# Token stage: combine-weight transposes over four PSUM banks, with the fp16 high half and part of the fp32 copy moved to the scalar engine

A Trainium2 kernel in raw Bass, reviewed for correctness before it was run.

## The reference

~~~python
import numpy as np
import jax
import jax.numpy as jnp
def _softmax(x, axis=-1):
    return jax.nn.softmax(x, axis=axis)
def _gelu(x):
    return jax.nn.gelu(x, approximate=True)
def _silu(x):
    return jax.nn.silu(x)
def _sigmoid(x):
    return jax.nn.sigmoid(x)
def _layernorm(x, axis=-1, eps=1e-05):
    m = jnp.mean(x, axis=axis, keepdims=True)
    v = jnp.var(x, axis=axis, keepdims=True)
    return (x - m) / jnp.sqrt(v + eps)
def _scatter_add(tgt, idx, src, axis=0):
    return tgt.at[idx].add(src)
def _segment_sum(src, seg, n):
    return jax.ops.segment_sum(src, seg, n)
kernel_name = 'mk_early_fusion_d1_tok_img256_r4_ef3f9c'
def setup_inputs(seed: int=0):
    np.random.seed(seed)
    _w = jnp.asarray
    def _rec_inputs():
        import jax
        import jax.numpy as jnp
        _rk = jax.random.key(seed)
        x = -0.000928989 + 1.00043 * jax.random.normal(jax.random.fold_in(_rk, 1), (64, 64, 64, 1), jnp.float32)
        txt = 0.142909 + 0.418953 * jax.random.normal(jax.random.fold_in(_rk, 2), (64, 32, 64), jnp.float32)
        return (x, txt)
    x, txt = _rec_inputs()
    def _L0_tok_setup():
        import jax, jax.numpy as jnp
        import numpy as np
        B, S, D_A, D_V, D_U, L, M1, M2 = (16, 64, 3, 32, 1, 4, 12, 12)
        MID = 4 * D_U
        def conv1x1(x, w, b):
            return jnp.einsum('bixy,oi->boxy', x, w) + b[None, :, None, None]
        def fourier_layer(x, fw_i):
            Bm, C, M, N = x.shape
            x_ft = jnp.fft.rfft2(x, s=(M, N), norm='ortho')
            w_lo = fw_i[0, ..., 0] + 1j * fw_i[0, ..., 1]
            w_hi = fw_i[1, ..., 0] + 1j * fw_i[1, ..., 1]
            lo = jnp.einsum('bixy,ioxy->boxy', x_ft[:, :, :M1, :M2], w_lo)
            hi = jnp.einsum('bixy,ioxy->boxy', x_ft[:, :, -M1:, :M2], w_hi)
            out_ft = jnp.zeros(x_ft.shape, dtype=x_ft.dtype)
            out_ft = out_ft.at[:, :, :M1, :M2].set(lo)
            out_ft = out_ft.at[:, :, -M1:, :M2].set(hi)
            return jnp.fft.irfft2(out_ft, s=(M, N), norm='ortho')
        def make_grid(b, sx, sy):
            gx = jnp.broadcast_to(jnp.linspace(0.0, 1.0, sx)[None, :, None], (b, sx, sy))
            gy = jnp.broadcast_to(jnp.linspace(0.0, 1.0, sy)[None, None, :], (b, sx, sy))
            return jnp.stack([gx, gy], axis=-1)
        key = jax.random.key(seed)
        ks = jax.random.split(key, 12)
        sc_v = 1.0 / np.sqrt(D_V)
        inp = {'x': jax.random.normal(ks[0], (B, S, S, D_A - 2), dtype=jnp.float32), 'p_w': jax.random.normal(ks[1], (D_V, D_A), dtype=jnp.float32) / np.sqrt(D_A), 'p_b': jnp.zeros((D_V,), dtype=jnp.float32), 'fw': jax.random.normal(ks[2], (L, 2, D_V, D_V, M1, M2, 2), dtype=jnp.float32) * sc_v, 'w1_w': jax.random.normal(ks[3], (L, D_V, D_V), dtype=jnp.float32) * sc_v, 'w1_b': jnp.zeros((L, D_V), dtype=jnp.float32), 'w2_w': jax.random.normal(ks[4], (L, D_V, D_V), dtype=jnp.float32) * sc_v, 'w2_b': jnp.zeros((L, D_V), dtype=jnp.float32), 'q1_w': jax.random.normal(ks[5], (MID, D_V), dtype=jnp.float32) * sc_v, 'q1_b': jnp.zeros((MID,), dtype=jnp.float32), 'q2_w': jax.random.normal(ks[6], (D_U, MID), dtype=jnp.float32) / np.sqrt(MID), 'q2_b': jnp.zeros((D_U,), dtype=jnp.float32)}
        return inp
    _L0_tok_all = _L0_tok_setup()
    _L0_tok_in = {k: v for k, v in _L0_tok_all.items() if k in ('p_w', 'p_b', 'fw', 'w1_w', 'w1_b', 'w2_w', 'w2_b', 'q1_w', 'q1_b', 'q2_w', 'q2_b')}
    del _L0_tok_all
    def _L0_attn_setup():
        import jax, jax.numpy as jnp
        import numpy as np
        TEMPERATURE = 1.0
        W_BLEND = 0.8
        EPS = 1e-12
        def _l2norm(x):
            n = jnp.sqrt(jnp.sum(x * x, axis=-1, keepdims=True))
            return x / jnp.maximum(n, EPS)
        key = jax.random.key(seed)
        feats = jax.random.normal(key, (4, 512, 64), dtype=jnp.float32)
        return {'feats': feats}
    _L0_attn_all = _L0_attn_setup()
    _L0_attn_in = {k: v for k, v in _L0_attn_all.items() if k in ()}
    del _L0_attn_all
    def _L0_ffn_setup():
        import jax, jax.numpy as jnp
        import numpy as np
        D_MODEL = 64
        EXPERT_DIM = 128
        NUM_EXPERTS = 8
        TOP_K = 2
        SEQ_LEN = 512
        BATCH = 2
        key = jax.random.key(seed)
        ks = jax.random.split(key, 8)
        s = 0.02
        x = jax.random.normal(ks[0], (SEQ_LEN, BATCH, D_MODEL), dtype=jnp.float32)
        Wg = jax.random.normal(ks[1], (D_MODEL, NUM_EXPERTS), dtype=jnp.float32) * s
        bg = jax.random.normal(ks[2], (NUM_EXPERTS,), dtype=jnp.float32) * s
        bias = jnp.zeros((NUM_EXPERTS,), dtype=jnp.float32)
        W1 = jax.random.normal(ks[3], (NUM_EXPERTS, D_MODEL, EXPERT_DIM), dtype=jnp.float32) * s
        b1 = jax.random.normal(ks[4], (NUM_EXPERTS, EXPERT_DIM), dtype=jnp.float32) * s
        W2 = jax.random.normal(ks[5], (NUM_EXPERTS, EXPERT_DIM, D_MODEL), dtype=jnp.float32) * s
        b2 = jax.random.normal(ks[6], (NUM_EXPERTS, D_MODEL), dtype=jnp.float32) * s
        return {'x': x, 'Wg': Wg, 'bg': bg, 'bias': bias, 'W1': W1, 'b1': b1, 'W2': W2, 'b2': b2}
    _L0_ffn_all = _L0_ffn_setup()
    _L0_ffn_in = {k: v for k, v in _L0_ffn_all.items() if k in ('Wg', 'bg', 'bias', 'W1', 'b1', 'W2', 'b2')}
    del _L0_ffn_all
    return {'x': x, 'txt': txt, 'L0_tok_p_w': _L0_tok_in['p_w'], 'L0_tok_p_b': _L0_tok_in['p_b'], 'L0_tok_fw': _L0_tok_in['fw'], 'L0_tok_w1_w': _L0_tok_in['w1_w'], 'L0_tok_w1_b': _L0_tok_in['w1_b'], 'L0_tok_w2_w': _L0_tok_in['w2_w'], 'L0_tok_w2_b': _L0_tok_in['w2_b'], 'L0_tok_q1_w': _L0_tok_in['q1_w'], 'L0_tok_q1_b': _L0_tok_in['q1_b'], 'L0_tok_q2_w': _L0_tok_in['q2_w'], 'L0_tok_q2_b': _L0_tok_in['q2_b'], 'L0_ffn_Wg': _L0_ffn_in['Wg'], 'L0_ffn_bg': _L0_ffn_in['bg'], 'L0_ffn_bias': _L0_ffn_in['bias'], 'L0_ffn_W1': _L0_ffn_in['W1'], 'L0_ffn_b1': _L0_ffn_in['b1'], 'L0_ffn_W2': _L0_ffn_in['W2'], 'L0_ffn_b2': _L0_ffn_in['b2']}
def reference(x, txt, L0_tok_p_w, L0_tok_p_b, L0_tok_fw, L0_tok_w1_w, L0_tok_w1_b, L0_tok_w2_w, L0_tok_w2_b, L0_tok_q1_w, L0_tok_q1_b, L0_tok_q2_w, L0_tok_q2_b, L0_ffn_Wg, L0_ffn_bg, L0_ffn_bias, L0_ffn_W1, L0_ffn_b1, L0_ffn_W2, L0_ffn_b2):
    import jax
    import jax.numpy as jnp
    def _L0_tok_ref(x, p_w, p_b, fw, w1_w, w1_b, w2_w, w2_b, q1_w, q1_b, q2_w, q2_b):
        import jax, jax.numpy as jnp
        import numpy as np
        B, S, D_A, D_V, D_U, L, M1, M2 = (16, 64, 3, 32, 1, 4, 12, 12)
        MID = 4 * D_U
        def conv1x1(x, w, b):
            return jnp.einsum('bixy,oi->boxy', x, w) + b[None, :, None, None]
        def fourier_layer(x, fw_i):
            Bm, C, M, N = x.shape
            x_ft = jnp.fft.rfft2(x, s=(M, N), norm='ortho')
            w_lo = fw_i[0, ..., 0] + 1j * fw_i[0, ..., 1]
            w_hi = fw_i[1, ..., 0] + 1j * fw_i[1, ..., 1]
            lo = jnp.einsum('bixy,ioxy->boxy', x_ft[:, :, :M1, :M2], w_lo)
            hi = jnp.einsum('bixy,ioxy->boxy', x_ft[:, :, -M1:, :M2], w_hi)
            out_ft = jnp.zeros(x_ft.shape, dtype=x_ft.dtype)
            out_ft = out_ft.at[:, :, :M1, :M2].set(lo)
            out_ft = out_ft.at[:, :, -M1:, :M2].set(hi)
            return jnp.fft.irfft2(out_ft, s=(M, N), norm='ortho')
        def make_grid(b, sx, sy):
            gx = jnp.broadcast_to(jnp.linspace(0.0, 1.0, sx)[None, :, None], (b, sx, sy))
            gy = jnp.broadcast_to(jnp.linspace(0.0, 1.0, sy)[None, None, :], (b, sx, sy))
            return jnp.stack([gx, gy], axis=-1)
        b, sx, sy = (x.shape[0], x.shape[1], x.shape[2])
        grid = make_grid(b, sx, sy)
        h = jnp.concatenate([x, grid], axis=-1)
        h = jnp.transpose(h, (0, 3, 1, 2))
        h = conv1x1(h, p_w, p_b)
        for i in range(L):
            x1 = fourier_layer(h, fw[i])
            x1 = jax.nn.relu(conv1x1(x1, w1_w[i], w1_b[i]))
            x1 = conv1x1(x1, w2_w[i], w2_b[i])
            h = h + x1
        h = conv1x1(h, q1_w, q1_b)
        h = jax.nn.relu(h)
        h = conv1x1(h, q2_w, q2_b)
        return jnp.squeeze(h)
    def _L0_attn_ref(feats):
        import jax, jax.numpy as jnp
        import numpy as np
        TEMPERATURE = 1.0
        W_BLEND = 0.8
        EPS = 1e-12
        def _l2norm(x):
            n = jnp.sqrt(jnp.sum(x * x, axis=-1, keepdims=True))
            return x / jnp.maximum(n, EPS)
        B, N, C = feats.shape
        f = _l2norm(feats.reshape(B * N, C))
        scores = jnp.matmul(f, f.T) / TEMPERATURE
        attn = jax.nn.softmax(scores, axis=-1)
        feats_att = jnp.matmul(attn, f)
        feats_fcm = f * W_BLEND + feats_att * (1.0 - W_BLEND)
        return _l2norm(feats_fcm.reshape(B, N, C))
    def _L0_ffn_ref(x, Wg, bg, bias, W1, b1, W2, b2):
        import jax, jax.numpy as jnp
        import numpy as np
        D_MODEL = 64
        EXPERT_DIM = 128
        NUM_EXPERTS = 8
        TOP_K = 2
        SEQ_LEN = 512
        BATCH = 2
        x_flat = x.reshape(-1, D_MODEL)
        gate_logits = x_flat @ Wg + bg + bias
        topk_vals, topk_idx = jax.lax.top_k(gate_logits, TOP_K)
        topk_w = jax.nn.softmax(topk_vals, axis=-1)
        combine = (jax.nn.one_hot(topk_idx, NUM_EXPERTS, dtype=x.dtype) * topk_w[..., None]).sum(axis=1)
        h = jax.nn.relu(jnp.einsum('td,edh->teh', x_flat, W1) + b1)
        y = jnp.einsum('teh,ehd->ted', h, W2) + b2
        out = jnp.einsum('ted,te->td', y, combine)
        return out.reshape(x.shape)
    h = _L0_tok_ref(x, L0_tok_p_w, L0_tok_p_b, L0_tok_fw, L0_tok_w1_w, L0_tok_w1_b, L0_tok_w2_w, L0_tok_w2_b, L0_tok_q1_w, L0_tok_q1_b, L0_tok_q2_w, L0_tok_q2_b)
    h = jnp.concatenate([h, txt], axis=1)
    h = h + _L0_attn_ref(_layernorm(h, axis=-1))
    h = h + _L0_ffn_ref(_layernorm(h, axis=-1), L0_ffn_Wg, L0_ffn_bg, L0_ffn_bias, L0_ffn_W1, L0_ffn_b1, L0_ffn_W2, L0_ffn_b2)
    return h
_drawn_inputs = setup_inputs
def setup_inputs(seed=0):
    import zlib
    import numpy as np
    out = dict(_drawn_inputs(seed))
    spreads = {'L0_tok_p_b': (0.0, 0.1),
     'L0_tok_w1_b': (0.0, 0.1),
     'L0_tok_w2_b': (0.0, 0.1),
     'L0_tok_q1_b': (0.0, 0.1),
     'L0_ffn_bias': (0.0, 0.268)}
    factors = {'L0_ffn_bg': 7.379, 'L0_ffn_b1': 8.0}
    for name, (base, spread) in spreads.items():
        noise = np.random.default_rng([zlib.crc32(name.encode()), seed]).standard_normal(out[name].shape)
        drawn = base * np.exp(spread * noise) if base else spread * noise
        out[name] = jnp.asarray(drawn.astype(out[name].dtype))
    for name, factor in factors.items():
        out[name] = (out[name] * factor).astype(out[name].dtype)
    return out
~~~

## The kernel before

This version passed the check below.

Parts that the change does not touch are left out, as marked.

~~~python
from contextlib import ExitStack
import numpy as np
import concourse.bass as bass
from concourse import mybir
ALU = mybir.AluOpType
ACT = mybir.ActivationFunctionType
AX = mybir.AxisListType
F32 = mybir.dt.float32
F16 = mybir.dt.float16
P = 128
B = 64
S = 64
C = 32
L = 4
MODES = 12
KX = 2 * MODES
MID = 4
OCT = 8
NOCT = C // OCT
N = OCT * B
XP = 16
CH = MODES * B
HC = CH // 2
TXT = 32
SEQ = S + TXT
D = 64
NT = 48
E = 8
HID = 128
# ... lines 30 to 94 left out
def operator_stage(nc, A, scratch, tokens_out):
    with ExitStack() as ctx:
        def sb(name, shape, dt=F32):
            return ctx.enter_context(nc.sbuf_tensor(name, shape, dt))
        def sem(name):
            return ctx.enter_context(nc.semaphore(name))
        TT = 5
# ... lines 102 to 143 left out
        ps = ctx.enter_context(nc.psum_tensor("ps", [P, 8, 512], F32))
# ... lines 145 to 156 left out
        ident, bmask = tab[:, T_ID:T_ID + P], tab[:, T_BM:T_BM + 16]
        scale, unscale = scl[:, 4:5], scl[:, 5:6]
        const_ld, zeroed, x_ld = sem("const_ld"), sem("zeroed"), sem("x_ld")
        sp_passed, pool_passed, pe_passed = sem("sp_passed"), sem("pool_passed"), sem("pe_passed")
# ... lines 161 to 178 left out
        NCONST = 9 + 4 * 3
# ... lines 180 to 209 left out
        A_STEPS = MODES // 2
        T_PARTS = ((0, 8), (8, 12), (12, 16))
        X_STEPS = {14: (0,), 15: (1, 2), 16: (3, 4), 17: (5,)}
        @block.sync
        def _(sp):
            prime(sp, *u_st)
            def const(dst, src):
                sp.dma_start(dst, src).then_inc(const_ld, 16)
            const(tab[:, :], A["table"][:, 0:T_SEL])
            sp.dma_start(xs, A["xt"]).then_inc(x_ld, 16)
# ... lines 220 to 260 left out
            def spectral(l, first):
                def w_load(c, q):
                    sp.dma_start(wch[:, q, :], A["fwt"][l, :, c, :]).then_inc(w_ld[q], 16)
                def rs_load(c, q):
                    for h in range(2):
                        for ri in range(2):
                            row, n = 64 * h + 32 * ri, (OCT if first else C)
                            src = r_d[0:n, KX * ri + MODES * h + c, :]
                            sp.dma_start(rs[row:row + n, q, :], src).then_inc(rs_ld[q], 16)
                def load(c, q, i):
                    if isinstance(c, int) and c < 4:
# ... lines 272 to 284 left out
            def octets(l, forward):
                def u_store(n, bt, src=None):
                    m = l * NOCT + n
                    wait_alone(sp, a_lo, m * MODES + 2 * bt + 2 + 1, sp_passed)
                    sp.dma_start(u_d[bass.ds(n * P, P), :, 2 * bt:2 * bt + 2, :],
                                 u[:, bt % 2, :, :, :] if src is None else src).then_inc(u_st[bt % 2], 16)
                def field_load(n, b, first):
                    m = l * NOCT + n
# ... lines 293 to 297 left out
                    for x2 in range(2):
                        for ri in range(2):
                            row, x0 = 48 * x2 + 24 * ri, n * P + S * ri + 32 * b + x2
                            src = u_d[bass.ds(x0, 16, 2), :, :, :].rearrange("x s y n -> (s y) x n")
                            dst = f16[row:row + 24, 8 * b:8 * b + 8, :, :].rearrange("p k g n -> p (k g) n")
                            sp.dma_start(dst, src).then_inc(ut_ld[b], 16)
                def main(n, more, after):
                    m = l * NOCT + n
# ... lines 306 to 358 left out
        def _(pool):
# ... lines 360 to 375 left out
            def octets(l, forward):
                def zt_load(n, stored=()):
                    wait_alone(pool, a_mm, (l * NOCT + n) * MODES + 1, pool_passed)
                    pool.dma_start(zt[48:49, 0, :], A["b1w"][bass.ds(l, 1), bass.ds(n * N, N)]).then_inc(zt_ld, 16)
                    for s in stored:
                        wait_alone(pool, s, l * 96 + 96, pool_passed)
                    src = z_d[:, :, bass.ds(n * OCT, OCT), :].rearrange("k (i g) o b -> g k i (o b)", g=2)
                    for g in range(2):
                        pool.dma_start(zt[64 * g:64 * g + 48, :, :], src[g]).then_inc(zt_ld, 16)
                zt_load(0, z_st[0] + z_st[1])
                with pool.Fori(1, NOCT) as n:
# ... lines 387 to 392 left out
        def forward_x_evac(on, m, j):
            eng = nc.scalar if on == 0 else nc.vector
            if j % 2 == on:
                eng.wait_ge(x_mm, m * 6 + j + 1)
                if register(m) or m > 0 or j >= 2:
                    for g in range(2):
                        eng.wait_ge(r_st[g][on], m * 48 + 16 * (j // 2))
                copy = nc.scalar.copy if on == 0 else nc.vector.tensor_copy
                copy(rr[:, on, :], ps_a[on]).then_inc(x_ev[on], 1)
        @block.scalar
        def _(act):
            prime(act, a_hi)
            def high_half(m, ky, q, to=None, banks=ps_a):
                act.wait_ge(a_mm, m * MODES + ky + 1 + 1)
                if to is None:
                    act.wait_ge(u_st[q // 2], m * 48 + ((ky - q) * 4 + 1))
                    to = u[:, q // 2, :, :, :]
                nc.scalar.activation(to[:, 0, q % 2, :], banks[ky % len(banks)], ACT.Copy, scale=scale).then_inc(a_hi, 1)
            def main(m, ob, forward, more, after):
                def step(k, q, i):
                    p = q % 2
                    if inside(k, 0, XP):
# ... lines 415 to 419 left out
                        for g in range(2):
                            if ob is None:
                                rc = by_octet(r[:, p, g, :])
                                nc.scalar.copy(rc[:, 0], xs[:, bass.ds(k * 2 + g, 1), :].rearrange(
                                    "p x (c b) -> p (x c) b", b=4))
                                nc.scalar.activation(rc[:, 1], rc[:, 3], ACT.Copy,
                                                     scale=tab[:, bass.ds(k * 2 + (T_GX + g), 1)]).then_inc(r_ok[g], 1)
                            else:
                                act.wait_ge(b_mm, (ob * XP + k) * 2 + g + 1 + 1)
                                nc.scalar.activation(by_octet(r[:, p, g, :]), octets_of(ps_b[p][g]), ACT.Relu,
                                                     scale=unscale).then_inc(r_ok[g], 1)
                    if forward and inside(k, 1, XP + 1):
                        act.wait_ge(y_mm, m * XP + k)
                        if isinstance(k, int) and k in (1, 5) and (register(m) or m > 0):
                            for stored in (t_st[0:1] if k == 1 else t_st[1:]):
                                act.wait_ge(stored, m * 64)
                        nc.scalar.copy(octets_of(half[:, k - 1, :]), by_octet(ps_f)).then_inc(y_ev, 1)
                    if more and isinstance(k, int) and k < A_STEPS:
                        for ky in (2 * k, 2 * k + 1):
# ... lines 439 to 449 left out
            def spectral(l, first):
                def step(c, q, i):
                    p = q % 2
                    if inside(c, 1, MODES + 1):
                        act.wait_ge(f_new, (l * MODES + c) * 2)
                        nc.scalar.copy(spec[:, c - 1, :], fst[:, 1 - p, :]).then_inc(f_cp, 1)
                        act.wait_ge(mix_mm, l * MODES + c)
                        if register(l, c) or c >= 3:
                            act.wait_ge(w1_mm, l * MODES + c - 2)
                        nc.scalar.copy(zc[:, 1 - p, :].rearrange("p (a n) -> p a n", a=2), ps_mix).then_inc(zc_ev, 1)
                    if inside(c, 0, MODES):
                        act.wait_ge(w_ld[q], l * 48 + ((c - q) * 4 + 16))
# ... lines 462 to 482 left out
        def _(dve):
# ... lines 484 to 507 left out
            for i in range(1 + L * NOCT):
                cols = wg[:, 0, 0:OCT] if i == 0 else wg[:, 1 + (i - 1) // NOCT, (i - 1) % NOCT * OCT:(i - 1) % NOCT * OCT + OCT]
                v.tensor_copy(wrep[:, P * i:P * i + P].rearrange("p (a o b) -> p a o b", a=4, b=4),
                              cols[:, None, :, None].broadcast_to([C, 4, OCT, 4]))
            v.tensor_copy(q1rep.rearrange("p (a o b) -> p a o b", a=4, b=4),
                          q1t[:, None, :, None].broadcast_to([C, 4, MID, 4])).then_inc(b_ok, 1)
# ... lines 514 to 524 left out
            def low_half(m, ky, q, to=None, banks=ps_a):
                dve.wait_ge(a_hi, m * MODES + ky + 1 + 1)
                to = u[:, q // 2, :, :, :] if to is None else to
                v.scalar_tensor_tensor(out=to[:, 1, q % 2, :], in0=banks[ky % len(banks)], scalar=scale,
                                       in1=to[:, 0, q % 2, :], op0=ALU.mult, op1=ALU.subtract).then_inc(a_lo, 1)
            def main(m, ob, forward, more, after):
# ... lines 531 to 561 left out
            def scale_of_layer(l):
# ... lines 563 to 576 left out
                then(v.tensor_scalar(unscale, scl[:, 3:4], 2.0 ** -24, None, ALU.mult))
                then(v.tensor_scalar(scale, scl[:, 6:7], 2.0 ** 14, None, ALU.mult))
                dve.sem_inc(scale_ok, 1)
            def spectral(l, first):
# ... lines 581 to 623 left out
            layers(dve, octets, spectral, epilogue)
        @block.tensor
        def _(pe):
            prime(pe, a_mm, b_mm)
            mm = nc.tensor.matmul
            pe.wait_ge(const_ld, 16 * NCONST)
            pe.wait_ge(b_ok, 7)
# ... lines 631 to 699 left out
            def spectral(l, first):
# ... lines 701 to 706 left out
                def step(c, q, i):
# ... lines 708 to 715 left out
                    if inside(c, 1, MODES + 1):
# ... lines 717 to 721 left out
                        for ky in range(MODES):
                            for h in range(2):
                                rows = slice(64 * h, 64 * h + 64)
                                last = mm(ps_mix[rows, ky // 6, B * (ky % 6):B * (ky % 6) + B],
                                          wch[rows, (q - 1) % 4, 64 * ky:64 * ky + 64], fst[rows, 1 - p, B * ky:B * ky + B],
# ... lines 727 to 736 left out
                pe.wait_ge(peak_ok, l * 7 + 2)
                nc.tensor.transpose(ps_a[0][0:1, 0:P], scl[:, 0:1], ident).then_inc(row_mm, 1)
                pe.wait_ge(one_ok, l + 1)
                mm(ps_a[1][:, 0:1], ones[:, :], scl[0:1, 1:2], start=True, stop=True).then_inc(all_mm, 1)
# ... lines 741 to 761 left out
def token_stage(nc, A, h_d, out):
    with ExitStack() as ctx:
        def sb(name, shape, dt=F32):
            return ctx.enter_context(nc.sbuf_tensor(name, shape, dt))
        def sem(name):
            return ctx.enter_context(nc.semaphore(name))
        NG = NT // 4
        HALVES = slice(0, NT // 2), slice(NT // 2, NT)
        NC = NT // 8
        SCALE = 256.0
        WSCALE = 1024.0
        tok = sb("tok", [P, NT, D])
        f = sb("f", [P, NT, D])
        att = sb("att", [P, NT, D])
        tmp = sb("tmp", [P, NT, D])
        z = att
        fhl = sb("fhl", [P, 3, NT, 2, D], F16)
        x = sb("x", [P, 3, NT * P], F16)
        zhl, zx = fhl[:, 0, :, :, :], x[:, 0, :]
        fj = sb("fj", [P, 2, D])
        e = sb("e", [P, 2, 1024])
        ot = sb("ot", [P, 512])
        rs = sb("rsum", [P, NT, NC])
        st = sb("st", [P, 8, NT])
        idt = sb("idt", [P, P])
        idh = sb("idh", [P, P], F16)
        self32 = sb("self32", [P, E * P])
        sel = sb("sel", [P, E * P], F16)
        w1 = sb("w1", [P, E, HID])
        w1h = sb("w1h", [P, 2, E, HID], F16)
        w2 = sb("w2", [P, E, D])
        wgt = sb("wgt", [P, E])
        wgh = sb("wgh", [P, 2, E], F16)
        wscl = sb("wscl", [P, 8])
        ones = sb("ones_tok", [1, P])
        b1 = sb("b1", [P, E])
        b2 = sb("b2", [P, 2, P])
        bgb = sb("bgb", [P, 2, E])
        order = sb("order", [P, E])
        lg = sb("lg", [P, NT, E])
        cw = sb("cw", [P, NT, E])
        pick = sb("pick", [P, 2, NT, E])
        wt32 = sb("wt32", [P, NT * P])
        wth = sb("wth", [P, NT * P], F16)
        wscale, wunscale = wscl[:, 5:6], wscl[:, 6:7]
        hb = e[:, :, :].rearrange("p a (b n) -> p a b n", b=2)
        hw = sb("hw", [P, 2, 2, 512])
        ps = ctx.enter_context(nc.psum_tensor("ps_tok", [P, 8, 512], F32))
        ld, small, chain, rooted = sem("ld"), sem("small"), sem("chain"), sem("rooted")
        sp_passed = sem("sp_passed_tok")
        to_root, root_ok = sem("to_root"), sem("root_ok")
        to_square, square_ok = sem("to_square"), sem("square_ok")
        peak_ok, row_mm, one_ok, all_mm, w1_ok = (sem(n) for n in (
            "wpeak_ok", "wrow_mm", "wone_ok", "wall_mm", "w1_ok"))
        idh_ok, split_ok = sem("idh_ok"), sem("split_ok")
        p_mm, p_ev = sem("p_mm"), [sem("p_ev0"), sem("p_ev1")]
        s_mm, exp_ok, fj_ok, pv_mm = (sem(n) for n in ("s_mm", "exp_ok", "fj_ok", "pv_mm"))
        ot_ok, ot_mm, att_ok = (sem(n) for n in ("ot_ok", "ot_mm", "att_ok"))
        zt_ok = [sem("zt_ok0"), sem("zt_ok1")]
        z_ok, zt_mm, lg_mm, cw_ok, wt_mm, wt_ok = (sem(n) for n in (
            "z_ok", "zt_mm", "lg_mm", "cw_ok", "wt_mm", "wt_ok"))
        h_mm, h_ok, wb_mm, hw_ok, y_mm, y_ok, yt_mm, o_ok, o_st = (sem(n) for n in (
            "th_mm", "th_ok", "wb_mm", "hw_ok", "ty_mm", "ty_ok", "yt_mm", "o_ok", "o_st"))
        N_LD, N_SMALL = 10, 11
        def prime(eng, *sems):
            for s in sems:
                eng.sem_inc(s, 1)
        block = ctx.enter_context(nc.Block())
        @block.sync
        def _(sp):
            tv = A["txt"].rearrange("b s d -> b (s d)")
            tf = tok[:, :, :].rearrange("p t d -> p (t d)")
            for b in range(4):
                sp.dma_start(tf[2 * b:2 * b + 121:8, :].rearrange("p (k n) -> p k n", k=12),
                             h_d[0:12, :, b, :].rearrange("k c n -> c k n")).then_inc(ld, 16)
                sp.dma_start(tf[2 * b + 1:2 * b + 122:8, 0:16 * D].rearrange("p (k n) -> p k n", k=4),
                             h_d[12:16, :, b, :].rearrange("k c n -> c k n")).then_inc(ld, 16)
            sp.dma_start(tf[1:P:2, 16 * D:], tv).then_inc(ld, 16)
            sp.dma_start(idt[:, :], A["table"][:, T_ID:T_ID + P]).then_inc(ld, 16)
            sp.wait_ge(rooted, 1)
            for dst, src in (
                    (self32[:, :], A["table"][:, T_SEL:T_END]),
                    (w1[0:64, :, :], A["ew1"].rearrange("e c h -> c e h")),
                    (w1[64:P, :, :], A["ew1"].rearrange("e c h -> c e h")),
                    (w2[:, :, :], A["ew2"].rearrange("e h c -> h e c")),
                    (wgt[0:64, :], A["wg"]), (wgt[64:P, :], A["wg"]),
                    (b1[:, :], A["eb1"]), (b2[0:E, 0, 0:D], A["eb2"]), (b2[0:E, 1, D:], A["eb2"]),
                    (bgb[:, 0, :], A["bg"]), (bgb[:, 1, :], A["bias"])):
                sp.dma_start(dst, src).then_inc(small, 16)
            ov = out.rearrange("b (r t) d -> (b r) (t d)", r=2)
            with sp.Fori(0, NC) as q:
                wait_alone(sp, o_ok, q + 1 + 1, sp_passed)
                sp.dma_start(ov[:, bass.ds(q * 8 * D, 8 * D)], tok[:, bass.ds(q * 8, 8), :].rearrange("p t d -> p (t d)")
                             ).then_inc(o_st, 16)
            sp.wait_ge(o_st, 16 * NC)
        @block.gpsimd
        def _(pool):
            g = nc.gpsimd
            g.memset(b2[:, :, :], 0.0)
            g.memset(wt32[:, :], 0.0)
            g.memset(wth[:, :], 0.0).then_inc(rooted, 1)
        def wide(col, n=D):
            return col[:, :, None].broadcast_to([P, col.shape[1], n])
        @block.vector
        def _(dve):
# ... lines 867 to 874 left out
            def root(ins):
                n_root[0] += 1
                ins.then_inc(to_root, 1)
            def center(src, dst, T):
                then(v.tensor_reduce(st[:, 0, T], src[:, T, :], AX.X, ALU.add))
                then(v.tensor_scalar(st[:, 0, T], st[:, 0, T], 1.0 / D, None, ALU.mult))
                v.tensor_tensor(dst[:, T, :], src[:, T, :], wide(st[:, 0, T]), ALU.subtract).then_inc(to_square, 1)
            n_square = [0]
            def squares(T):
# ... lines 884 to 889 left out
            dve.wait_ge(ld, 16 * N_LD)
            v.tensor_copy(idh[:, :], idt[:, :]).then_inc(idh_ok, 1)
            for T in HALVES:
                center(tok, f, T)
# ... lines 894 to 911 left out
            for i in range(E):
                v.memset(order[:, i:i + 1], float(E - i))
            with dve.Fori(NG // 4, NG // 2) as i:
                dve.wait_ge(p_mm, i * 2 + 2)
                v.tensor_copy(x[:, :, bass.ds(i * 1024 + 512, 512)], ps[:, 3:6, :]).then_inc(p_ev[1], 1)
# ... lines 917 to 963 left out
                dve.wait_ge(root_ok, 2 + half + 1)
                then(v.tensor_scalar(st[:, 4, T], st[:, 1, T], 1e-12, None, ALU.max))
                then(v.reciprocal(st[:, 5, T], st[:, 4, T]))
                then(v.tensor_tensor(att[:, T, :], att[:, T, :], wide(st[:, 5, T]), ALU.mult))
                then(v.tensor_tensor(tok[:, T, :], tok[:, T, :], att[:, T, :], ALU.add))
                center(tok, z, T)
            for T in HALVES:
                variance(T)
            for half, T in enumerate(HALVES):
                dve.wait_ge(root_ok, 4 + half + 1)
                then(v.reciprocal(st[:, 3, T], st[:, 2, T]))
                then(v.tensor_tensor(z[:, T, :], z[:, T, :], wide(st[:, 3, T]), ALU.mult))
                then(v.tensor_scalar(zhl[:, T, 0, :], z[:, T, :], SCALE, None, ALU.mult))
                v.scalar_tensor_tensor(out=zhl[:, T, 1, :], in0=z[:, T, :], scalar=SCALE, in1=zhl[:, T, 0, :],
                                       op0=ALU.mult, op1=ALU.subtract).then_inc(z_ok, 1)
            for i in range(NG // 2 + 1, NG, 2):
                dve.wait_ge(zt_mm, i + 1)
                v.tensor_copy(zx[:, 512 * i:512 * i + 512], ps[:, i % 2, :]).then_inc(zt_ok[1], 1)
            then(v.tensor_tensor(bgb[:, 0, :], bgb[:, 0, :], bgb[:, 1, :], ALU.add))
            dve.wait_ge(lg_mm, 1)
            then(v.scalar_tensor_tensor(out=lg[:, :, :], in0=ps[:, 2, 0:NT * E].rearrange("p (t e) -> p t e", e=E),
                                        scalar=wunscale, in1=bgb[:, 0:1, :].broadcast_to([P, NT, E]),
                                        op0=ALU.mult, op1=ALU.add))
            for n in range(2):
                top = st[:, 4 + n, :]
                then(v.tensor_reduce(top, lg[:, :, :], AX.X, ALU.max))
                then(v.tensor_tensor(pick[:, n, :, :], lg[:, :, :], wide(top, E), ALU.is_equal))
                then(v.tensor_tensor(pick[:, n, :, :], pick[:, n, :, :], order[:, None, :].broadcast_to([P, NT, E]),
                                     ALU.mult))
                then(v.tensor_reduce(st[:, 6, :], pick[:, n, :, :], AX.X, ALU.max))
                then(v.tensor_tensor(pick[:, n, :, :], pick[:, n, :, :], wide(st[:, 6, :], E), ALU.is_equal))
                if n == 0:
                    then(v.scalar_tensor_tensor(out=lg[:, :, :], in0=pick[:, 0, :, :], scalar=-3e38,
                                                in1=lg[:, :, :], op0=ALU.mult, op1=ALU.add))
            root(v.tensor_tensor(st[:, 6, :], st[:, 5, :], st[:, 4, :], ALU.subtract))
            dve.wait_ge(root_ok, n_root[0])
            then(v.tensor_scalar(st[:, 0, :], st[:, 6, :], 1.0, None, ALU.add))
            then(v.reciprocal(st[:, 1, :], st[:, 0, :]))
            then(v.tensor_tensor(st[:, 2, :], st[:, 1, :], st[:, 6, :], ALU.mult))
            then(v.tensor_tensor(cw[:, :, :], pick[:, 0, :, :], wide(st[:, 1, :], E), ALU.mult))
            then(v.tensor_tensor(lg[:, :, :], pick[:, 1, :, :], wide(st[:, 2, :], E), ALU.mult))
            v.tensor_tensor(cw[:, :, :], cw[:, :, :], lg[:, :, :], ALU.add).then_inc(cw_ok, 1)
            v.tensor_copy(sel[:, :], self32[:, :]).then_inc(cw_ok, 1)
            dve.wait_ge(rooted, 1)
            for i in range(NG):
                dve.wait_ge(wt_mm, i + 1)
                cols = slice(512 * i, 512 * i + 512)
                src = ps[0:E, 3 + i % 2, :]
                v.tensor_copy(wt32[0:E, cols], src)
                then(v.tensor_scalar(wth[0:E, cols], src, WSCALE, None, ALU.mult))
                v.scalar_tensor_tensor(out=wth[32:32 + E, cols], in0=src, scalar=WSCALE, in1=wth[0:E, cols],
                                       op0=ALU.mult, op1=ALU.subtract).then_inc(wt_ok, 1)
            with dve.Fori(0, NC) as q:
                for i in range(E):
                    for par in range(2):
                        dve.wait_ge(wb_mm, q * (2 * E) + (2 * i + par + 1))
                        dve.wait_ge(h_ok, q * (2 * E) + (2 * i + par + 1) + 1)
                        if i >= 2:
                            dve.wait_ge(y_mm, q * E + (i - 1))
                        v.tensor_tensor(hw[:, i % 2, par, :], ps[:, 4 + par, :], hb[:, i % 2, par, :], ALU.mult
                                        ).then_inc(hw_ok, 1)
                dve.wait_ge(y_mm, q * E + E)
                v.tensor_copy(ot[:, :], ps[:, 6, :]).then_inc(y_ok, 1)
                dve.wait_ge(yt_mm, q + 1)
                chunk = tok[:, bass.ds(q * 8, 8), :].rearrange("p (h s) d -> p s h d", h=2)
                v.tensor_tensor(chunk, ps[:, 7, :].rearrange("p (s h d) -> p s h d", s=4, h=2), chunk, ALU.add
                                ).then_inc(o_ok, 1)
        @block.scalar
        def _(act):
            prime(act, exp_ok, h_ok, *p_ev)
            def root(n, cols, T):
                act.wait_ge(to_root, n)
                nc.scalar.activation(st[:, cols, T], st[:, cols, T], ACT.Sqrt).then_inc(root_ok, 1)
            def square(n, src, T):
                act.wait_ge(to_square, n)
                nc.scalar.activation(tmp[:, T, :], src[:, T, :], ACT.Square).then_inc(square_ok, 1)
            for half, T in enumerate(HALVES):
                square(half + 1, f, T)
            for half, T in enumerate(HALVES):
                root(half + 1, slice(1, 3), T)
            with act.Fori(0, NG // 4) as i:
                for p in range(2):
                    act.wait_ge(p_mm, i * 2 + p + 1)
                    nc.scalar.copy(x[:, :, bass.ds(i * 1024 + 512 * p, 512)], ps[:, 3 * p:3 * p + 3, :]).then_inc(p_ev[p], 1)
            with act.Fori(NG // 4, NG // 2) as i:
                act.wait_ge(p_mm, i * 2 + 1)
                nc.scalar.copy(x[:, :, bass.ds(i * 1024, 512)], ps[:, 0:3, :]).then_inc(p_ev[0], 1)
            with act.Fori(0, NC) as ci:
                def step(j, p, i):
                    act.wait_ge(s_mm, ci * NT + j + 1)
                    if not (isinstance(j, int) and j < 2):
                        act.wait_ge(pv_mm, ci * NT + j - 1)
                    else:
                        act.wait_ge(ot_ok, ci + 1)
                    nc.scalar.activation(e[:, p, :], ps[:, 2 * p:2 * p + 2, :].rearrange("p a n -> p (a n)"), ACT.Exp,
                                         scale=1.0 / (SCALE * SCALE),
                                         accum_out=rs[:, bass.ds(j, 1), bass.ds(ci, 1)].rearrange("p t c -> p (t c)")
                                         ).then_inc(exp_ok, 1)
                paced(act, 0, 2, NT, NT, step)
            for src, cols, before in ((att, slice(1, 2), 2), (z, slice(1, 3), 4)):
                for half, T in enumerate(HALVES):
                    square(before + half + 1, src, T)
                for half, T in enumerate(HALVES):
                    root(before + half + 1, cols, T)
            for i in [*range(NG // 2), *range(NG // 2, NG, 2)]:
                act.wait_ge(zt_mm, i + 1)
                nc.scalar.copy(zx[:, 512 * i:512 * i + 512], ps[:, i % 2, :]).then_inc(zt_ok[0], 1)
            act.wait_ge(to_root, 7)
            nc.scalar.activation(st[:, 6, :], st[:, 6, :], ACT.Exp).then_inc(root_ok, 1)
            act.wait_ge(small, 16 * N_SMALL)
            act.wait_ge(w1_ok, 2)
            with act.Fori(0, NC) as q:
                for i in range(E):
                    for par in range(2):
                        act.wait_ge(h_mm, q * (2 * E) + (2 * i + par + 1))
                        if i >= 2:
                            act.wait_ge(hw_ok, q * (2 * E) + (2 * i + par - 3) + 1)
                        else:
                            act.wait_ge(hw_ok, q * (2 * E) + 1)
                        nc.scalar.activation(hb[:, i % 2, par, :], ps[:, 2 * (i % 2) + par, :], ACT.Relu,
                                             bias=b1[:, i:i + 1], scale=wunscale).then_inc(h_ok, 1)
        @block.tensor
        def _(pe):
            mm = nc.tensor.matmul
            pe.wait_ge(idh_ok, 1)
            def transposes(i):
                for p in range(2):
                    pe.wait_ge(p_ev[p], i + 1)
                    for kind in range(3):
                        for t in range(4):
                            src = fhl[:, kind, bass.ds(i * 8 + (4 * p + t), 1), :, :].rearrange("p t c d -> p (t c d)")
                            last = mm(ps[:, 3 * p + kind, P * t:P * t + P], src, idh[:, :], start=True, stop=True)
                    last.then_inc(p_mm, 1)
            for half in range(2):
                pe.wait_ge(split_ok, half + 1)
                with pe.Fori(NG // 4 * half, NG // 4 * (half + 1)) as i:
                    transposes(i)
            for p in range(2):
                pe.wait_ge(p_ev[p], NG // 2 + 1)
            pe.wait_ge(peak_ok, 1)
            nc.tensor.transpose(ps[0:1, 7, 0:P], wscl[:, 0:1], idt[:, :]).then_inc(row_mm, 1)
            pe.wait_ge(one_ok, 1)
            mm(ps[:, 7, P:P + 1], ones[:, :], wscl[0:1, 3:4], start=True, stop=True).then_inc(all_mm, 1)
            with pe.Fori(0, NC) as ci:
                def step(j, p, i):
                    if inside(j, 0, NT):
                        if not (isinstance(j, int) and j < 2):
                            pe.wait_ge(exp_ok, ci * NT + j - 1 + 1)
                        else:
                            pe.wait_ge(exp_ok, ci * NT + 1)
                        for h in range(2):
                            for kind in range(2):
                                last = mm(ps[:, 2 * p + h, :], x[:, 1 + kind, bass.ds(j * P, P)],
                                          x[:, 0, bass.ds(ci * 1024 + 512 * h, 512)], start=(kind == 0), stop=(kind == 1))
                        last.then_inc(s_mm, 1)
                    if inside(j, 1, NT + 1):
                        pe.wait_ge(exp_ok, ci * NT + j + 1)
                        pe.wait_ge(fj_ok, ci * NT + j)
                        if isinstance(j, int) and j == 1:
                            pe.wait_ge(ot_ok, ci + 1)
                        q = 1 - p
                        for h in range(2):
                            last = mm(ps[64 * h:64 * h + 64, 4, :], fj[:, q, :], e[:, q, 512 * h:512 * h + 512],
                                      start=isinstance(j, int) and j == 1, stop=isinstance(j, int) and j == NT)
                        last.then_inc(pv_mm, 1)
                paced(pe, 0, 2, NT, NT + 1, step)
                pe.wait_ge(ot_ok, ci + 1 + 1)
                pe.wait_ge(att_ok, ci + 1)
                for s in range(4):
                    last = nc.tensor.transpose(ps[:, 5, P * s:P * s + P], ot[:, P * s:P * s + P], idt[:, :])
                last.then_inc(ot_mm, 1)
            for i in range(NG):
                pe.wait_ge(z_ok, i // (NG // 2) + 1)
                if i >= 2:
                    late = max(i - 2 - NG // 2, 0)
                    if late % 2:
                        pe.wait_ge(zt_ok[1], late // 2 + 1)
                    else:
                        pe.wait_ge(zt_ok[0], i - 1 - late + late // 2)
                for s in range(4):
                    src = zhl[:, 4 * i + s, :, :].rearrange("p c d -> p (c d)")
                    last = mm(ps[:, i % 2, P * s:P * s + P], src, idh[:, :], start=True, stop=True)
                last.then_inc(zt_mm, 1)
            pe.wait_ge(w1_ok, 2)
            pe.wait_ge(zt_ok[0], NG // 2 + NG // 4)
            pe.wait_ge(zt_ok[1], NG // 4)
            for t in range(NT):
                for c in range(2):
                    last = mm(ps[:, 2, E * t:E * t + E], zx[:, P * t:P * t + P], wgh[:, c, :],
                              start=(c == 0), stop=(c == 1))
            last.then_inc(lg_mm, 1)
            pe.wait_ge(cw_ok, 2)
            for i in range(NG):
                if i >= 2:
                    pe.wait_ge(wt_ok, i - 1)
                for s in range(4):
                    last = nc.tensor.transpose(ps[0:E, 3 + i % 2, P * s:P * s + P], cw[:, 4 * i + s, :], idt[:, :])
                last.then_inc(wt_mm, 1)
            pe.wait_ge(wt_ok, NG)
            with pe.Fori(0, NC) as q:
                def down(i):
                    for par in range(2):
                        pe.wait_ge(hw_ok, q * (2 * E) + (2 * i + par + 1) + 1)
                        last = mm(ps[64 * par:64 * par + 64, 6, :], w2[:, i, :], hw[:, i % 2, par, :],
                                  start=False, stop=(i == E - 1))
                    last.then_inc(y_mm, 1)
                for i in range(E):
                    for par in range(2):
                        if i >= 2:
                            pe.wait_ge(h_ok, q * (2 * E) + (2 * i + par - 3) + 1)
                        else:
                            pe.wait_ge(h_ok, q * (2 * E) + 1)
                        for c in range(2):
                            last = mm(ps[:, 2 * (i % 2) + par, :], w1h[:, c, i, :],
                                      zx[:, bass.ds(q * 1024 + 512 * par, 512)], start=(c == 0), stop=(c == 1))
                        last.then_inc(h_mm, 1)
                    for par in range(2):
                        if i >= 1:
                            pe.wait_ge(hw_ok, q * (2 * E) + (2 * i + par - 1) + 1)
                        else:
                            pe.wait_ge(hw_ok, q * (2 * E) + 1)
                        mm(ps[:, 4 + par, :], sel[:, P * i:P * i + P], wth[:, bass.ds(q * 1024 + 512 * par, 512)],
                           start=True, stop=True).then_inc(wb_mm, 1)
                    if i == 0:
                        pe.wait_ge(y_ok, q + 1)
                        for par in range(2):
                            mm(ps[:, 6, :], b2[:, par, :], wt32[:, bass.ds(q * 1024 + 512 * par, 512)],
                               start=(par == 0), stop=False)
                    else:
                        down(i - 1)
                down(E - 1)
                pe.wait_ge(y_ok, q + 1 + 1)
                pe.wait_ge(o_ok, q + 1)
                for s in range(4):
                    last = nc.tensor.transpose(ps[:, 7, P * s:P * s + P], ot[:, P * s:P * s + P], idt[:, :])
                last.then_inc(yt_mm, 1)
def build_kernel(nc, A, out):
    scratch = {
        "z": nc.dram_tensor("modes_scratch", [2 * KX, MODES, C, B], F32).ap(),
        "r": nc.dram_tensor("new_modes_scratch", [C, 2 * KX, CH], F32).ap(),
        "u": nc.dram_tensor("inverse_scratch", [NOCT * P, 2, MODES, N], F16).ap(),
        "t": nc.dram_tensor("forward_scratch", [NOCT * S, 2, MODES, N], F32).ap(),
    }
    h_d = nc.dram_tensor("h_scratch", [XP, 16, 4, 4 * S], F32).ap()
    operator_stage(nc, A, scratch, h_d)
    token_stage(nc, A, h_d, out)
def kernel(**inputs):
# ... lines 1211 to 1218 left out
    arrays = {
# ... lines 1220 to 1229 left out
        "q1b": np.tile(np.repeat(tok("q1_b"), 4), 8)[:, None],
        "q2c": np.tile(np.repeat(tok("q2_w")[0], 4), 8)[:, None],
# ... lines 1232 to 1245 left out
    A = {name[3:]: nc.dram_tensor(name, a.shape, mybir.dt.from_np(a.dtype), kind="ExternalInput").ap()
         for name, a in arrays.items()}
    out = nc.dram_tensor("out_dram", (B, SEQ, D), F32, kind="ExternalOutput").ap()
# ... lines 1249 to 1252 left out
~~~

## The change

After gating, the combine weights are transposed and split into an fp16 high half, an fp16 low half and an fp32 copy. All three used to be produced by the vector engine from two rotating PSUM banks. The scalar engine now writes the high half and the even fp32 chunks, and the vector engine writes the low half and the odd fp32 chunks. A new semaphore `wt_hi` passes each chunk from one engine to the other, and four banks let the tensor engine run further ahead.

~~~diff
--- before.py
+++ after.py
@@ -812,8 +812,9 @@
         to_root, root_ok = sem("to_root"), sem("root_ok")
         to_square, square_ok = sem("to_square"), sem("square_ok")
         peak_ok, row_mm, one_ok, all_mm, w1_ok = (sem(n) for n in (
             "wpeak_ok", "wrow_mm", "wone_ok", "wall_mm", "w1_ok"))
+        wt_hi = sem("wt_hi")
         idh_ok, split_ok = sem("idh_ok"), sem("split_ok")
         p_mm, p_ev = sem("p_mm"), [sem("p_ev0"), sem("p_ev1")]
         s_mm, exp_ok, fj_ok, pv_mm = (sem(n) for n in ("s_mm", "exp_ok", "fj_ok", "pv_mm"))
         ot_ok, ot_mm, att_ok = (sem(n) for n in ("ot_ok", "ot_mm", "att_ok"))
@@ -1005,13 +1006,13 @@
             v.tensor_tensor(cw[:, :, :], cw[:, :, :], lg[:, :, :], ALU.add).then_inc(cw_ok, 1)
             v.tensor_copy(sel[:, :], self32[:, :]).then_inc(cw_ok, 1)
             dve.wait_ge(rooted, 1)
             for i in range(NG):
-                dve.wait_ge(wt_mm, i + 1)
                 cols = slice(512 * i, 512 * i + 512)
-                src = ps[0:E, 3 + i % 2, :]
-                v.tensor_copy(wt32[0:E, cols], src)
-                then(v.tensor_scalar(wth[0:E, cols], src, WSCALE, None, ALU.mult))
+                src = ps[0:E, 3 + i % 4, :]
+                dve.wait_ge(wt_hi, i + 1)
+                if i % 2:
+                    v.tensor_copy(wt32[0:E, cols], src)
                 v.scalar_tensor_tensor(out=wth[32:32 + E, cols], in0=src, scalar=WSCALE, in1=wth[0:E, cols],
                                        op0=ALU.mult, op1=ALU.subtract).then_inc(wt_ok, 1)
             with dve.Fori(0, NC) as q:
                 for i in range(E):
@@ -1069,8 +1070,15 @@
                 act.wait_ge(zt_mm, i + 1)
                 nc.scalar.copy(zx[:, 512 * i:512 * i + 512], ps[:, i % 2, :]).then_inc(zt_ok[0], 1)
             act.wait_ge(to_root, 7)
             nc.scalar.activation(st[:, 6, :], st[:, 6, :], ACT.Exp).then_inc(root_ok, 1)
+            act.wait_ge(rooted, 1)
+            for i in range(NG):
+                cols = slice(512 * i, 512 * i + 512)
+                act.wait_ge(wt_mm, i + 1)
+                if i % 2 == 0:
+                    nc.scalar.copy(wt32[0:E, cols], ps[0:E, 3 + i % 4, :])
+                nc.scalar.activation(wth[0:E, cols], ps[0:E, 3 + i % 4, :], ACT.Copy, scale=WSCALE).then_inc(wt_hi, 1)
             act.wait_ge(small, 16 * N_SMALL)
             act.wait_ge(w1_ok, 2)
             with act.Fori(0, NC) as q:
                 for i in range(E):
@@ -1153,12 +1161,12 @@
                               start=(c == 0), stop=(c == 1))
             last.then_inc(lg_mm, 1)
             pe.wait_ge(cw_ok, 2)
             for i in range(NG):
-                if i >= 2:
-                    pe.wait_ge(wt_ok, i - 1)
+                if i >= 4:
+                    pe.wait_ge(wt_ok, i - 3)
                 for s in range(4):
-                    last = nc.tensor.transpose(ps[0:E, 3 + i % 2, P * s:P * s + P], cw[:, 4 * i + s, :], idt[:, :])
+                    last = nc.tensor.transpose(ps[0:E, 3 + i % 4, P * s:P * s + P], cw[:, 4 * i + s, :], idt[:, :])
                 last.then_inc(wt_mm, 1)
             pe.wait_ge(wt_ok, NG)
             with pe.Fori(0, NC) as q:
                 def down(i):
~~~

## The check

The check is the build for the chip, then a run in the instruction-level simulator with its race detector on. The run must end, and the outputs must be finite and agree with the reference within bounds. The ways it can end:

A. it passes
B. a data race: two accesses to the same memory (SBUF, PSUM or DRAM) that nothing orders, a PSUM bank conflict among them
C. a semaphore race: a wait that different increments can meet, or an increment or clear that is not ordered with a wait and can change what the wait sees
D. deadlock or hang: instructions wait on each other for ever, whether the build finds the cycle, the simulator stops, or the run times out
E. NaN or inf turns up in an output or on the way
F. wrong values: finite, but they differ from the reference by more than the check allows
G. a read of memory that was never written or still holds another tile's data, or an access out of bounds
H. the build refuses the kernel: no space, an operand or instruction that the hardware rules do not allow, or a check of the builder such as low-precision accumulation
I. the chip stops the program with an error

## The review, before the run

The chain for chunk `i` is: PE transposes, `wt_mm`, ACT, `wt_hi`, DVE, `wt_ok`, back to PE. NG is 12.

**PSUM reuse in the rotation.** PE writes bank `3 + i % 4`, so banks 3 to 6. For `i >= 4` it waits `wt_ok >= i - 3`, which is the increment of chunk `i - 4`, the last user of that bank. For i=4 the wait is for 1, given by DVE's `scalar_tensor_tensor` of chunk 0. That instruction starts only after `wt_hi >= 1`, so ACT's reads of bank 3 have ended too. At i=11 the wait is for 8, which is chunk 7 in bank 6. Each count fits.

**ACT against DVE on one bank.** Two engines reading one bank would collide. DVE waits `wt_hi, i + 1` before either of its reads. The increment sits on ACT's last read of the chunk, the `ACT.Copy` activation. The even-chunk `nc.scalar.copy` has no increment of its own, but it precedes that activation on an in-order engine. The operator stage uses the same pattern before `r_ok`. ACT's next chunk is in another bank.

**Banks 5 and 6, newly used here.** Bank 5 last held the attention transposes. DVE consumes those before it raises `cw_ok`, and PE waits `cw_ok, 2`. Bank 6 has no earlier token-stage user in the code shown. This is the place deserving least trust, because the expert loop's first trip enters banks 5 and 6 on primed values: `y_ok` at `q + 1`, and `hw_ok` at `q * (2 * E) + 1`. Those primes say nothing about chunks 10 and 11. `pe.wait_ge(wt_ok, NG)` does: it covers all DVE reads and, through `wt_hi`, all ACT reads. Bank 3, reused for the hidden layer, is covered by the same wait.

**Written bits.** The expert sum in bank 6 begins with `start=(par == 0)` over all 128 partitions, so bits left by the transposes are cleared. The broadcast products in banks 4 and 5 use `start=True`.

**SBUF.** Pool zeroes `wt32` and `wth`. ACT now writes both and has gained `act.wait_ge(rooted, 1)`; DVE keeps its own. Even and odd chunks of `wt32` occupy disjoint columns. ACT writes `wth[0:E]` and DVE writes `wth[32:32 + E]`. DVE's read of `wth[0:E, cols]` follows `wt_hi`, replacing the old `then`. PE reads both tensors only after `wt_ok` reaches 12. The `wt32` write of either engine precedes an increment feeding that count.

**Semaphores.** ACT raises `wt_hi` 12 times and DVE waits for 1 to 12. `wt_mm` and `wt_ok` each have one producer in order. No prime is needed, since every wait is for at least 1. Neighbouring semaphores keep their counts.

**Deadlock.** ACT enters the loop after the softmax `Exp`. DVE needs that for `cw_ok`, and PE needs `cw_ok` for the first transpose. ACT's later waits on `small` and `w1_ok` gate nothing in this loop. PE can be four chunks ahead and closes no cycle.

**Legality and values.** ACT reads PSUM partitions 0:8 and writes SBUF, which is allowed. `ACT.Copy` with a scale is used elsewhere in the kernel, and immediate scales are used on `Exp`. Weights are at most 1, so `WSCALE` = 1024 stays well within fp16. The low half subtracts the stored high half, so a rounding difference on ACT would cancel. Each transposed chunk fills 4 × 128 = 512 columns, so no unwritten bytes are read. The vector instruction's SBUF operands start where they did before.

For the chain count, removing `then` calls matters only if that count is hard-coded. The helper is not shown, but its calls within Python loops suggest a running count.

Chances: A 93, B 2.5, C 1, D 1, E 0.3, F 0.8, G 0.4, H 0.8, I 0.2.

Forecast: A

## The result

The version passed the check.

## An earlier try

An earlier version of this change failed with a data race:

~~~text
PsumBankConflict: PSUM bank conflict (core 0): DVE READ(ps_tok) and the earlier Activation READ(ps_tok) both use PSUM bank 4, partitions 0-31, and nothing orders them: the earlier instruction is Activation instruction #1545 and engine DVE is only synchronized with Activation instructions through #1544. Two engines may not access one 2048-byte PSUM bank within the same 32-partition quadrant at the same time, reads included and whether or not their bytes overlap (here partitions 0-7 on Activation and 0-7 on DVE): the bank is one single-ported RAM per partition and the hardware does not arbitrate. On trn2 the NEFF runs to completion and NRT reports TRAINIUM_NC_ERROR_TYPE_PSUM_COLLISION (NRT_EXEC_COMPLETED_WITH_ERR, code 1004), a colliding read can return corrupted data and a colliding Activation or DVE write is mostly dropped; measured for every pairing of a PE write, an Activation read or write and a DVE read or write in one block, clean across quadrants and across banks. Order the two with a semaphore wait, or put them on different banks. (neuron-cc's scheduler fences such pairs, in a pass concourse does not run; Tile serializes the accesses to each PSUM bank.)
[cut]
~~~

From that version to this one:

~~~diff
--- before.py
+++ after.py
@@ -1003,22 +1003,21 @@
             then(v.tensor_tensor(st[:, 2, :], st[:, 1, :], st[:, 6, :], ALU.mult))
             then(v.tensor_tensor(cw[:, :, :], pick[:, 0, :, :], wide(st[:, 1, :], E), ALU.mult))
             then(v.tensor_tensor(lg[:, :, :], pick[:, 1, :, :], wide(st[:, 2, :], E), ALU.mult))
             v.tensor_tensor(cw[:, :, :], cw[:, :, :], lg[:, :, :], ALU.add).then_inc(cw_ok, 1)
             v.tensor_copy(sel[:, :], self32[:, :]).then_inc(cw_ok, 1)
             dve.wait_ge(rooted, 1)
             for i in range(NG):
                 cols = slice(512 * i, 512 * i + 512)
                 src = ps[0:E, 3 + i % 4, :]
+                dve.wait_ge(wt_hi, i + 1)
                 if i % 2:
-                    dve.wait_ge(wt_mm, i + 1)
                     v.tensor_copy(wt32[0:E, cols], src)
-                dve.wait_ge(wt_hi, i + 1)
                 v.scalar_tensor_tensor(out=wth[32:32 + E, cols], in0=src, scalar=WSCALE, in1=wth[0:E, cols],
                                        op0=ALU.mult, op1=ALU.subtract).then_inc(wt_ok, 1)
             with dve.Fori(0, NC) as q:
                 for i in range(E):
                     for par in range(2):
                         dve.wait_ge(wb_mm, q * (2 * E) + (2 * i + par + 1))
                         dve.wait_ge(h_ok, q * (2 * E) + (2 * i + par + 1) + 1)
                         if i >= 2:
                             dve.wait_ge(y_mm, q * E + (i - 1))
~~~

## Which parts matter

Each of these was run through the same check:

- the change without its part at lines 1009 to 1013 (from `dve.wait_ge(wt_mm, i + 1)`) of the kernel before: failed with a data race ("PsumBankConflict: PSUM bank conflict (core 0): Activation READ(ps_tok) and the earlier DVE READ(ps_tok) both use PSUM bank 3, partitions 0-31, and nothing orders them: the earlier instruction is DVE instruction #1786 and engine Activation is only synchronized with DVE instructions through #1784. Two engines may not access one 2048-byte PSUM bank within the same 32-partition quadrant at the same time, reads included and whether or not their bytes overlap (here partitions 0-7 on DVE and 0-7 on Activation): the bank is one single-ported RAM per partition an")
- the change without its part at lines 1073 to 1073 (from `act.wait_ge(small, 16 * N_SMALL)`) of the kernel before: deadlocked ("DeadlockException: Deadlock detected! / simulate(): machine quiescent with 52 timeline(s) still parked — deadlock: /   core 0 I-10258: parked on SemWait { wait: SyncWait { sync_type: semaphore, id: 214, ant_name: Some("th_mm"), wait_mode: sem_ge_reg, wait_value: None, wait_reg: Some("Activation_tmp_10255") }, receive_overhead_ns: 4 }")
- the change without its part at lines 1157 to 1160 (from `if i >= 2:`) of the kernel before: read memory that it had not written, or went out of bounds ("RuntimeError: Attempt to read data for psum tensor ps_tok (id: 2) accessed memory that's potentially conflicting with /   - ps (line 144, ")

## Why

The riskiest place is the double reading of each bank. ACT and DVE both read `ps[0:E, 3 + i % 4, :]`, and the earlier try was stopped exactly there.

In that try DVE's odd-chunk copy waited only for `wt_mm`, and `dve.wait_ge(wt_hi, i + 1)` came after the copy. `wt_mm` is also what releases ACT, so both engines could read the bank at once. The message names bank 4, which holds chunks with `i % 4 == 1`: 1, 5 and 9, all odd. Both accesses were reads of partitions 0-7. The Trainium skill's page on PSUM, the partial sum buffer, says that two engines reading one bank and quadrant together collide, reads included.

This version puts `dve.wait_ge(wt_hi, i + 1)` before both DVE reads. ACT raises `wt_hi` on its scaled activation, its last read of the chunk. On even chunks `nc.scalar.copy` comes first on the same engine and carries no increment. Had the increment sat on that copy, the later activation would have been unordered against DVE (not run).

The run that kept the old DVE loop confirms the point from the other side. That loop waited for `wt_mm` and read `3 + i % 2`, while ACT had also started reading. It failed on bank 3, an ACT read against an earlier DVE read.

The second place is the pairing of producer and readers over four banks. With the old PE lines the transposes went only to banks 3 and 4, while the readers went on to 5 and 6. That run ended in a read of `ps_tok` memory which the simulator reported as potentially conflicting with `ps`, the operator stage's tensor. The message is cut and prints no bank. Bank 6 at chunk 3 fits best, because bank 5 had already been written by the attention transposes and no earlier token-stage write of bank 6 is shown. This is an inference.

PE reuse is ordered by `pe.wait_ge(wt_ok, i - 3)`: at i = 4 it needs one increment, from DVE's last read of chunk 0. That read followed `wt_hi`, so ACT is covered too. A looser `i - 4` would let PE write bank 3 while it may still be read (not run).

The third place is the chain itself. Without the ACT loop nothing raises `wt_hi`. DVE would stand at its first `wt_hi` wait, so `wt_ok` stays at 0. PE would stop at the fifth transpose group, before the expert loop that raises `h_mm`. ACT, with no loop to run, goes on to its own expert loop. The message shows ACT parked on `th_mm`, the name of `h_mm`, which agrees.

The hand-over to the expert loop rests on `pe.wait_ge(wt_ok, NG)`, 12 increments covering the last reads of banks 3 to 6. Primed `hw_ok` and `y_ok` say nothing about these reads. Bank 6's sum starts with `start=(par == 0)`, which clears bits left by the transposes.

The two halves still add up, to within the rounding of the low half, because DVE subtracts the stored high half, whichever engine rounded it.

The evidence does not settle several single lines. `wt_ok, NG`, ACT's wait on `rooted` and the `i - 3` count were not removed alone. Some of the bank 5 readers are in lines left out.

## On a chip

The pass does not show whether moving work to the scalar engine saves time, nor whether its fp16 rounding on a chip matches the simulator's; nothing shown covers either. The Trainium skill's page on PSUM says colliding readers can get wrong data near the edge of the overlap even without the error being raised, so on a chip the semaphore order on these banks has to hold by itself.

## The review in hindsight

The forecast was right. The deciding step was: "DVE waits `wt_hi, i + 1` before either of its reads. The increment sits on ACT's last read of the chunk". That is the order which the earlier try lacked for its odd-chunk copy, and the review treated two reads as a conflict instead of passing over them.

The ranking is not borne out by the runs shown. The review gave least trust to the hand-over of banks 5 and 6 to the expert loop. The runs shown broke at the shared reads, at the bank pairing and at the missing producer. The hand-over was argued soundly from `pe.wait_ge(wt_ok, NG)`, but no run tests that line alone. The remark on the hidden `then` helper stayed a guess about lines left out.

## What to carry to other kernels

When work on one PSUM tile is split between two engines, list every access each engine makes of that bank, and check that the second engine's wait is for the first engine's last access and stands before its own first access, not merely before the read that needs the other's result. A wait on the common producer releases both engines together and orders nothing between them, and two reads are enough for a conflict. When the bank rotation changes, change writer and all readers together, and check that each wait on a free bank names the last reader of its previous use and that any other reader is ordered before that one.
